# A change to a kernel

A Trainium2 kernel in raw Bass. Each change is traced through the code before it is run; then its result is given, and at the end why.

## The inputs

From the reference program:

~~~python
kernel_name = 'mk_vit_tower_cls_d1_tok_img256_r4_bac19c'
~~~

The reference program's inputs, by name, type and shape:

~~~text
x: float32 [8, 64, 128, 64]
cls_tok: float32 [1, 1, 64]
L0_tok_W: float32 [64, 1152]
L0_attn_WQ: float32 [64, 64]
L0_attn_WK: float32 [64, 64]
L0_attn_WV: float32 [64, 64]
L0_ffn_Wr: float32 [64, 8]
L0_ffn_br: float32 [8]
L0_ffn_W1: float32 [8, 64, 64]
L0_ffn_b1: float32 [8, 64]
L0_ffn_g1: float32 [8, 64]
L0_ffn_be1: float32 [8, 64]
L0_ffn_m1: float32 [8, 64]
L0_ffn_v1: float32 [8, 64]
L0_ffn_W2: float32 [8, 64, 64]
L0_ffn_b2: float32 [8, 64]
L0_ffn_g2: float32 [8, 64]
L0_ffn_be2: float32 [8, 64]
L0_ffn_m2: float32 [8, 64]
L0_ffn_v2: float32 [8, 64]
L0_ffn_Wo: float32 [8, 64, 64]
L0_ffn_bo: float32 [8, 64]
~~~

## The kernel

This version passes the check below. Parts that the changes do not touch are left out, as marked.

~~~python
from contextlib import ExitStack
import numpy as np
import concourse.bass as bass
from concourse import mybir
F32 = mybir.dt.float32
F32R = mybir.dt.float32r
ALU = mybir.AluOpType
ACT = mybir.ActivationFunctionType
AX = mybir.AxisListType.X
NB, C, T, V = 8, 64, 128, 64
D = 64
NTOK = 16
# ... lines 13 to 15 left out
NT = S // 128
# ... lines 17 to 20 left out
NEXP, NPAIR = 8, 4
CH = 512
QG = 4
# ... lines 24 to 36 left out
def tower(nc, x, cls_tok, tok_W, WQ, WK, WV, Wr, br, W1, b1, g1, be1, m1, v1,
          W2, b2, g2, be2, m2, v2, Wo, bo, ident_in, dft_in, out):
    ctx = ExitStack()
    def sb(name, shape, dt=F32):
        return ctx.enter_context(nc.sbuf_tensor(name, shape, dt))
# ... lines 42 to 45 left out
    with ctx:
# ... lines 47 to 52 left out
        xc = sb("xc", [128, NT, D])
        sq = sb("sq", [128, NT, D])
        e32 = [sb(f"e32_{i}", [128, NT, D]) for i in range(2)]
        gwp = sb("gwp", [128, QG, 2, 64])
        pick = sb("pick", [128, NPAIR, 2, D])
        bo2 = sb("bo2", [64, 2, D])
        xc2 = sb("xc2", [128, NT, D])
        e232 = sb("e232", [128, NT, D])
        facc = sb("facc", [128, 1, CH])
        eT = [sb(f"eT{i}", [128, CH]) for i in range(2)]
# ... lines 63 to 66 left out
        PT = [sb(f"PT{g}", [128, 4 * (g + 1), CH]) for g in range(2)]
        PTd = sb("PTd", [128, NT, CH])
        WB = PTd
        UT = sb("UT", [128, CH])
        U2 = [sb("U0", [128, CH]), UT]
# ... lines 72 to 74 left out
        E2T = sb("E2T", [128, NB, CH])
# ... lines 76 to 78 left out
        ident = sb("ident", [128, 128])
# ... lines 80 to 98 left out
        negc2 = sb("negc2", [128, NEXP])
        WrB = sb("WrB", [128, 2 * NEXP])
# ... lines 101 to 105 left out
        s1, c1 = bn_s[:, 0, :], bn_c[:, 0, :]
# ... lines 107 to 112 left out
        st = sb("st", [128, 4, NT])
        st2 = sb("st2", [128, 4, NT])
        pz = sb("pz", [128, 5, QG])
        pzl = sb("pzl", [128, 5, QG])
        cst = sb("cst", [128, 16])
# ... lines 118 to 123 stand in the diff
        ccx = sb("ccx", [8, D])
        e2c = sb("e2c", [8, D])
        e2cT = sb("e2cT", [64, 8])
        h1c = sb("h1c", [128, NPAIR, 8])
        t2c = sb("t2c", [64, NEXP, 8])
# ... lines 129 to 131 left out
        dgs, s2B = Hs[:, 0:CH], Hs[:, CH:CH + NPAIR * D]
        EPs = EP[:, :, :].rearrange("p a n -> p (a n)")
        Wraw = EPs[:, 2496:2496 + NF * C].rearrange("p (f c) -> p f c", c=C)
        turn = EPs[:, 0:2496].rearrange("p (a d) -> p a d", d=D)
        sumO = xc2[:, 0:5, :]
# ... lines 137 to 142 stand in the diff
              [EPs[:, CH * e:CH * e + CH] for e in range(NEXP)]]
        yT = [UT, Z[:, 0:CH]]
        Sp = [pb(f"Sp{i}", [128, 2 * CH]) for i in range(2)]
        PTB = pb("PTB", [128, 2 * CH])
        PTp = [PTB[:, CH * i:CH * i + CH] for i in range(2)]
        MM = pb("MM", [128, 2 * CH])
        M0, M1 = MM[:, 0:CH], MM[:, CH:2 * CH]
        L1p = [[Sp[i][:, CH * c:CH * c + CH] for c in range(2)] for i in range(2)]
# ... lines 151 to 167 left out
        s_ready, negm_done, exp_done, tri_done, p_done, pt_ready, pt_done = (
            sem(n) for n in "s_ready negm_done exp_done tri_done p_done pt_ready pt_done".split())
        u_ready, u_done, o_ready, p0_arg, p0_exp, p0_done, tot_done, rinv_done = (
# ... lines 171 to 174 left out
        n2_sum, n2_mean, n2_cent, n2_sq, n2_ss, n2_var, n2_rstd = (
            sem(n) for n in "n2_sum n2_mean n2_cent n2_sq n2_ss n2_var n2_rstd".split())
        e2_done, facc_done, e2t_ready, e2t_done = (
            sem(n) for n in "e2_done facc_done e2t_ready e2t_done".split())
        passed_pool, passed_dve, passed_pe = (
            sem(n) for n in "passed_pool passed_dve passed_pe".split())
        l1_ready, h1_done, l2_ready, t_done = (
            sem(n) for n in "l1_ready h1_done l2_ready t_done".split())
        l3_ready, y_done, ysum_done, tr_ready, o_done, hw_done = (
            sem(n) for n in "l3_ready y_done ysum_done tr_ready o_done hw_done".split())
        oc_done = sem("oc_done")
        st_out = [sem(f"st_out{i}") for i in range(2)]
        once = {
            "pool_steps": """const_set const_set const_set const_set ag_z gwp_z bo_z wr_z u0_z pick_made pick_made pick_made c_var c_rstd bn_var bn_m bn_rstd bn_scale bn_ms bn_shift
                bn_c2z bn_diag bn_w2
# ... lines 190 to 202 stand in the diff
            engine, = (steps for steps in once.values() if step in steps)
            return [0, *(place + 1 for place, name in enumerate(engine) if name == step)][max(n, 0)]
        def up_to_last(batches):
            return min(batches, NB) if isinstance(batches, int) else batches
        def at(value):
            return max(value, 0) if isinstance(value, int) else value
        def bc(ap, n):
            return ap.unsqueeze(2).to_broadcast([ap.shape[0], ap.shape[1], n])
        def bct(ap, n):
            return ap.unsqueeze(1).to_broadcast([ap.shape[0], n, ap.shape[1]])
        def Hb(b, t0=0, n=NT):
            return H[:, bass.ds(b, 1), t0 * D:(t0 + n) * D].rearrange("p a (t d) -> p (a t) d", d=D)
        def chunks(t):
            if t < QG:
# ... lines 217 to 224 stand in the diff
            return L2p[p % 2 if NPAIR * b + p >= NPAIR * (NB - 1) - 1 else 0]
        def place(t):
            return 2 * (t % QG) + t // QG
        def tile_of(p, down):
            return NT - 1 - p if down else p
        def chunks_at(p, down):
            if not down:
                return chunks(p)
            t = NT - 1 - p
# ... lines 234 to 240 stand in the diff
        @block.sync
        def _(sp):
            sp.dma_start(ident[:, :], ident_in).then_inc(ld_first, 16)
# ... lines 244 to 293 left out
        def _(pool):
# ... lines 295 to 299 left out
            pool.memset(agT[:, :], 0.0).then_inc(pool_steps, 1)
            pool.memset(gwp[:, :, :, :], 0.0).then_inc(pool_steps, 1)
# ... lines 302 to 308 stand in the diff
            pool.tensor_tensor(turn[:, 22:NANG, :], bct(eye2[:, :], NANG - 22), bc(dft[:, 22:NANG], D), ALU.mult).then_inc(turn_high, 1)
            pool.wait_ge(turn_high, 1)
            pool.tensor_copy(pick[0:64, :, :, :], eye2[0:64, 0:NEXP].rearrange("p (a s) -> p a s", s=2)
                             .unsqueeze(3).to_broadcast([64, NPAIR, 2, D])).then_inc(pool_steps, 1)
            for s in range(2):
                pool.tensor_copy(pick[64:128, :, 1 - s, :], eye2[64:128, NEXP + s:2 * NEXP:2]
                                 .unsqueeze(2).to_broadcast([64, NPAIR, D])).then_inc(pool_steps, 1)
            pool.wait_ge(pool_steps, nth("pick_made", 3))
            pool.wait_ge(dve_steps, nth("c_ss", 1))
            pool.tensor_scalar(st[:, 2, 0:1], st[:, 1, 0:1], 1.0 / D, EPS_LN, ALU.mult, ALU.add).then_inc(pool_steps, 1)
# ... lines 319 to 409 left out
            def last_batch(b):
                tri(b, 2, True)
                tri(b, 3, True)
                add_class(b - 1, 1)
                tri(b, 4, True)
# ... lines 415 to 425 stand in the diff
                pool.wait_ge(pv_done, 2 * b + order + 1)
                hb = Hb(b, QG * g, QG)
                pool.tensor_tensor(hb, hb, pv[:, :, :], ALU.add).then_inc(pvs_done, 1)
            def class_h():
                pool.wait_ge(dve_steps, nth("k_a0", 1))
                pool.tensor_tensor(ccx[:, :], v0B[0:8, :], clsS[:, 6:7].to_broadcast([8, D]), ALU.mult).then_inc(pool_steps, 1)
                pool.wait_ge(pool_steps, nth("k_h1", 1))
                pool.tensor_tensor(h2c[:, :], ccx[:, :], c0B[0:8, :], ALU.add).then_inc(pool_steps, 1)
            def class_rstd():
                pool.wait_ge(dve_steps, nth("k_ss", 1))
                pool.tensor_scalar(clsS[:, 10:11], clsS[:, 9:10], 1.0 / D, EPS_LN, ALU.mult, ALU.add).then_inc(pool_steps, 1)
# ... lines 437 to 468 left out
        def _(act):
            def copy(dst, src):
                return act.activation(dst, src, ACT.Copy)
# ... lines 472 to 517 left out
            def expo(b, q, p, down=False):
                act.wait_ge(negm_done, at(8 * b + p + 1))
                act.wait_ge(p_done, at(8 * b + p - 1))
                t = tile_of(p, down)
                n = 128 * t
                act.activation(EP[:, p % 2, n:n + 128], W4[p % 4][:, n:n + 128], ACT.Exp, bias=negm[q][:, t:t + 1],
                               scale=-1.0).then_inc(exp_done, 1)
                if t > 0:
                    act.activation(EP[:, p % 2, 0:n], W4[p % 4][:, 0:n], ACT.Exp, bias=negm[q][:, t:t + 1],
                                   scale=-1.0).then_inc(left_done, 1)
            def pt_copy(b, p, down=False):
                t = tile_of(p, down)
                for i, k0, n in chunks_at(p, down):
                    act.wait_ge(pt_ready, at(NCH * b + i + 1))
                    g, tq = t // QG, t % QG
                    if t in ((QG - 1,) if down else (0, QG)):
                        act.wait_ge(u_ready, at(2 * (b - 1) + g + 1))
                    copy((PTd if down and g else PT[g])[:, k0:k0 + n, 128 * tq:128 * tq + 128],
                         PTp[i % 2][:, 0:128 * n].rearrange("p (k q) -> p k q", q=128)).then_inc(pt_done, 1)
# ... lines 537 to 548 stand in the diff
            def ln2_sq(b):
                act.wait_ge(n2_cent, at(b + 1))
                act.wait_ge(e2t_ready, at(b))
                act.activation(e232[:, :, :], xc2[:, :, :], ACT.Square).then_inc(n2_sq, 1)
            def e2t_copy(b, bank):
                act.wait_ge(e2t_ready, at(b + 1))
# ... lines 555 to 561 stand in the diff
                               bias=c1[:, p:p + 1], scale=s1[:, p:p + 1]).then_inc(h1_done, 2)
            z_copy(0)
            act.wait_ge(pe_steps, nth("bn_T", 1))
            copy(bn[:, :, :, :], M1[:, 320:360].rearrange("p (n l a) -> p n l a", n=5, l=2)).then_inc(act_steps, 1)
            h_copy(0)
            act.wait_ge(pe_steps, nth("c_e0T", 1))
            copy(e0T[:, :], M1[0:64, 3 * D:3 * D + 128]).then_inc(act_steps, 1)
            ln1_sq(0, 0)
            act.wait_ge(pe_steps, nth("bn_rows", 1))
            copy(s2B, Q0[:, 0:NPAIR * D]).then_inc(act_steps, 1)
# ... lines 572 to 588 left out
            def pairs(b, q, y_next=True):
# ... lines 590 to 605 left out
                pt_copy(b, 4)
                sr_copy(b + 1, 1 - q, M1[:, 0:2 * NT])
# ... lines 608 to 615 stand in the diff
                if y_next:
                    h_copy(b + 2)
                pt_copy(b, 6)
                expo(b + 1, 1 - q, 0, not y_next)
# ... lines 620 to 655 left out
                pairs(2 * j + 2, 0)
# ... lines 657 to 678 stand in the diff
            copy(UT[:, :], M1[:, :]).then_inc(u_done, 1)
            pt_copy(b, 4, True)
# ... lines 681 to 715 stand in the diff
            for i in range(NPAIR):
                act.wait_ge(pe_steps, nth("q_bc", i + 1))
                copy(WB[:, 2 * i:2 * i + 2, :], Sp[i % 2][:, :].rearrange("p (e s) -> p e s", e=2)).then_inc(act_steps, 1)
            def y_copy(b):
                act.wait_ge(l3_ready, at(4 * b + 4))
                act.wait_ge(tr_ready, at(b - 1))
                copy(yT[b % 2][:, :], Q0 if b == NB - 1 else M1).then_inc(y_done, 1)
# ... lines 723 to 728 stand in the diff
                    h1_wide(n)
            y_copy(NB - 1)
        @block.vector
        def _(dve):
            dve.wait_ge(ld_first, 32)
            dve.tensor_tensor(eye2[:, :], ident[:, 0:D], ident[:, D:2 * D], ALU.add).then_inc(eye2_done, 1)
            dve.wait_ge(eye2_done, 1)
            dve.tensor_tensor(turn[:, 0:22, :], bct(eye2[:, :], 22), bc(dft[:, 0:22], D), ALU.mult).then_inc(turn_low, 1)
# ... lines 737 to 784 left out
            def mask(b, q, p, down=False):
                dve.wait_ge(tri_done, at(8 * b + p + 1))
                t = tile_of(p, down)
                if t > 0:
                    dve.wait_ge(left_done, at(7 * b + p + (1 if down else 0)))
                n = 128 * (t + 1)
                dve.scalar_tensor_tensor(out=W4[p % 4][:, 0:n], in0=W4[p % 4][:, 0:n], scalar=0.0, in1=EP[:, p % 2, 0:n],
                                         op0=ALU.not_equal, op1=ALU.mult,
                                         accum_out=rsum[q][:, t:t + 1]).then_inc(p_done, 1)
# ... lines 794 to 814 left out
            def o_norm(b, g):
                dve.wait_ge(o_ready, at(2 * b + g + 1))
                dve.wait_ge(h2_done, at(2 * b + g))
                dve.tensor_tensor(ot[:, :, :], M1[:, 0:QG * D].rearrange("p (t d) -> p t d", d=D), bc(pz[:, 3, :], D),
                                  ALU.mult).then_inc(ot_done, 1)
# ... lines 820 to 830 left out
            def ln2_e(b):
                dve.wait_ge(n2_rstd, at(b + 1))
                dve.tensor_tensor(e2tok, xc2[:, :, :].rearrange("p (c i) d -> p c i d", c=2),
                                  st2[:, 3, :].rearrange("p (c i) -> p c i", c=2).unsqueeze(3).to_broadcast([128, 2, QG, D]),
                                  ALU.mult).then_inc(e2_done, 1)
# ... lines 836 to 840 left out
            def class_max():
                dve.wait_ge(pe_steps, nth("k_r0T", 1))
                dve.tensor_reduce(clsS[:, 0:1], M0[0:8, 0:128], AX, ALU.min).then_inc(dve_steps, 1)
                dve.wait_ge(dve_steps, nth("k_max", 1))
                dve.tensor_scalar(clsS[:, 1:2], w00[0:8, 0:1], -SCALE, clsS[:, 0:1], ALU.mult, ALU.min).then_inc(dve_steps, 1)
                dve.wait_ge(dve_steps, nth("k_max2", 1))
                dve.scalar_tensor_tensor(out=clsS[:, 2:3], in0=w00[0:8, 0:1], scalar=SCALE, in1=clsS[:, 1:2],
                                         op0=ALU.mult, op1=ALU.add).then_inc(dve_steps, 1)
            def class_weight():
                dve.wait_ge(act_steps, nth("k_exp", 1))
                dve.scalar_tensor_tensor(out=clsS[:, 4:5], in0=w00[0:8, 0:1], scalar=0.0, in1=clsS[:, 3:4],
                                         op0=ALU.not_equal, op1=ALU.mult).then_inc(dve_steps, 1)
                dve.wait_ge(dve_steps, nth("k_p0", 1))
                dve.tensor_scalar(clsS[:, 5:6], clsS[:, 4:5], EPS_SUM, None, ALU.add).then_inc(dve_steps, 1)
                dve.wait_ge(dve_steps, nth("k_tot", 1))
                dve.reciprocal(clsS[:, 5:6], clsS[:, 5:6]).then_inc(dve_steps, 1)
                dve.wait_ge(dve_steps, nth("k_rc", 1))
                dve.tensor_tensor(clsS[:, 6:7], clsS[:, 4:5], clsS[:, 5:6], ALU.mult).then_inc(dve_steps, 1)
            def class_centre():
                dve.wait_ge(pool_steps, nth("k_h2", 1))
                dve.reduce_sum(clsS[:, 7:8], h2c[:, :], AX).then_inc(dve_steps, 1)
                dve.wait_ge(dve_steps, nth("k_sum", 1))
                dve.tensor_scalar(clsS[:, 8:9], clsS[:, 7:8], -1.0 / D, None, ALU.mult).then_inc(dve_steps, 1)
                dve.wait_ge(dve_steps, nth("k_mean", 1))
                dve.tensor_scalar(ccx[:, :], h2c[:, :], clsS[:, 8:9], None, ALU.add).then_inc(dve_steps, 1)
# ... lines 866 to 945 left out
            def last_ss(name, half):
                dve.wait_ge(act_steps, nth("t_sq" + name, 1))
                dve.reduce_sum(st[:, 1, half], sq[:, half, :], AX).then_inc(dve_steps, 1)
            def last_add(t, pz_, o):
                dve.scalar_tensor_tensor(out=H[:, b, D * t:D * t + D], in0=o, scalar=pz_[:, 3, t % QG:t % QG + 1],
                                         in1=H[:, b, D * t:D * t + D], op0=ALU.mult, op1=ALU.add,
                                         accum_out=st[:, 0, t:t + 1]).then_inc(dve_steps, 1)
            def last_e(c, half):
                dve.wait_ge(pool_steps, nth("t_rstd" + "BA"[c], 1))
                return dve.tensor_tensor(eltok[:, c, :, :], xc[:, half, :], bc(st[:, 3, half], D), ALU.mult)
            A, B = slice(QG, NT), slice(0, QG)
            class_arg(b - 1, 0, 1)
            smax(b, 1, 2, True)
            smax(b, 1, 3, True)
# ... lines 960 to 1029 stand in the diff
            dve.reciprocal(gs9[:, 2, :], gs9[:, 1, :]).then_inc(dve_steps, 1)
            dve.wait_ge(dve_steps, nth("q_rc", 1))
            for r in range(2):
                dve.tensor_tensor(gwp[:, :, r, 0:2 * NEXP].rearrange("p i (c e) -> p i c e", c=2),
                                  gl9[:, 0:NT, :].rearrange("p (i c) e -> p i c e", c=2),
# ... lines 1035 to 1042 stand in the diff
                    dve.wait_ge(l2_ready, at(8 * b + e + 1))
                    dve.wait_ge(l3_ready, at(4 * (b - 1) + p - 3))
                    dve.scalar_tensor_tensor(out=t2[b % 2][e], in0=l2_bank(b, p)[s], scalar=negc2[:, e:e + 1], in1=WB[:, e, :],
                                             op0=ALU.max, op1=ALU.mult).then_inc(t_done, 1)
            def y_sum(b):
                dve.wait_ge(y_done, at(b + 1))
                dve.tensor_tensor(yT[b % 2][:, :], yP[b // (NB - 1)][0], yT[b % 2][:, :], ALU.add).then_inc(ysum_done, 1)
# ... lines 1050 to 1078 left out
        def _(pe):
            ON = dict(start=True, stop=True)
# ... lines 1081 to 1181 left out
            def score(b, q, p, down=False):
# ... lines 1183 to 1192 left out
            def p_turn(b, p, late=0, paired=False, down=False):
                for i, k0, n in chunks_at(p, down):
# ... lines 1195 to 1210 left out
                    for k in range(n):
                        ins = pe.transpose(PTp[i % 2][:, 128 * k:128 * k + 128],
# ... lines 1213 to 1223 stand in the diff
                nk = QG * (g + 1)
                hi = nk if hi is None else hi
                if paired:
                    pe.wait_ge(pt_done, at(NCH * b + (NCH if g else QG)))
# ... lines 1228 to 1230 left out
                elif lo == 0:
                    pe.wait_ge(pt_done, at(NCH * b + (NCH if g else QG)))
                    pe.wait_ge(ot_done, at(2 * b + g))
                    if g == 0:
# ... lines 1235 to 1242 stand in the diff
                                    start=(k < 2), stop=(k >= nk - 2), skip_group_check=True)
# ... lines 1244 to 1250 stand in the diff
            def e2_turn(b, bank, paired=False, e2=e232):
                pe.wait_ge(e2_done, at(b + 1))
                if paired:
                    pe.wait_ge(negm_done, at(8 * (b + 2) + 1))
                for i in range(QG):
                    ins = pe.transpose(bank[:, 128 * i:128 * i + 128], e2[:, 2 * i:2 * i + 2, :], ident[:, :])
                ins.then_inc(e2t_ready, 1)
# ... lines 1258 to 1314 left out
            def layer1(n, free=None):
                b, p = n // NPAIR, n % NPAIR
                pe.wait_ge(e2t_done, b + 1)
# ... lines 1318 to 1328 stand in the diff
                        ins = pe.matmul(l1_bank(n)[64 * s:64 * s + 64, CH * c:CH * c + CH],
                                        W1f[rows, 128 * p + 64 * s:128 * p + 64 * s + 64], E2T[rows, b, :], **ON)
                ins.then_inc(l1_ready, 2)
# ... lines 1332 to 1354 left out
            def pairs(b, q, y_next=True, y_more=True):
# ... lines 1356 to 1381 left out
                p_turn(b, 5, paired=True)
                if y_next:
                    y_piece(b + 2, q, 6)
# ... lines 1385 to 1398 stand in the diff
                if not y_next:
                    pe.wait_ge(dve_steps, nth("bn_bo", 2))
                e2_turn(b - 1, Sp[0] if y_next else M0, paired=y_next)
# ... lines 1402 to 1406 left out
                if y_next:
                    pe.wait_ge(e2t_done, at(b))
# ... lines 1409 to 1417 left out
            def layer2(b, p):
                if b == 0 and p == 0:
                    pe.wait_ge(dve_steps, nth("c_m", 2))
                elif b == 0 and p == 1:
                    pe.wait_ge(dve_steps, nth("q_wbc", 1))
                elif b == 0 and p == 2:
                    pe.wait_ge(t_done, 2)
                else:
# ... lines 1426 to 1432 stand in the diff
                        half = 64 * (1 - s if c else s)
                        ins = pe.matmul(l2_bank(b, p)[c][half:half + 64, :], W2f[rows, p, :], h1[b % 4][rows, c, p, :], **ON)
                        if s == 1:
                            ins.then_inc(l2_ready, 1)
            def layer3(b, j):
                if j == 0 and b == 0:
                    pe.wait_ge(oc_done, 1)
                    pe.wait_ge(dve_steps, nth("q_wbc", 1))
# ... lines 1441 to 1457 left out
            def turn_out(b):
# ... lines 1459 to 1462 left out
                for i in range(QG):
                    ins = pe.transpose(yP[b // (NB - 1)][0][:, 128 * i:128 * i + 128], yT[b % 2][:, 128 * i:128 * i + 128], ident[:, :])
# ... lines 1465 to 1471 stand in the diff
                    rows = slice(64 * r, 64 * r + 64)
                    ins = pe.matmul(L1p[i % 2][r], pick[rows, i, :, :], wT[rows, :], **ON)
                ins.then_inc(pe_steps, 1)
            score(b, 1, 2, True)
# ... lines 1476 to 1493 stand in the diff
            for k in range(NT):
                q0 = 128 * max(0, k - QG)
                top = D if k % 4 in (1, 2) else 0
# ... lines 1497 to 1518 stand in the diff
            for i in range(1, QG):
                ins = pe.matmul(M0[:, D * i:D * i + D], U2[0][:, 128 * i:128 * i + 128], WVT[:, :], **ON)
# ... lines 1521 to 1550 stand in the diff
                for s in range(2):
# ... lines 1552 to 1565 stand in the diff
            pe.wait_ge(act_steps, nth("q_wTc", 1))
            for i in range(QG):
# ... lines 1568 to 1573 stand in the diff
            weight_rows(3)
            pe.wait_ge(t_done, 4)
            pe.wait_ge(pool_steps, nth("c_t", 1))
            for e in range(NEXP):
# ... lines 1578 to 1580 left out
            layer2(0, 3)
            pe.wait_ge(act_steps, nth("c_y", 1))
# ... lines 1583 to 1589 stand in the diff
                layer3(b - 1, 3)
                layer2(b, 1)
                for n in L1_AT[b][0]:
                    layer1(n)
                layer2(b, 2)
                turn_out(b - 1)
                for n in L1_AT[b][1]:
# ... lines 1597 to 1627 left out
~~~

## The check

Each version is built for the chip and then run in the instruction-level simulator with its race detector on. The run must end, and the outputs must be finite and agree with the reference within bounds. A version can fail by a data race, a semaphore race, a deadlock, NaN or inf, wrong values, a read of memory that it has not written, or a refusal by the build. The simulator fills memory that was never written with NaN and refuses most reads of bytes that still belong to an earlier tile.

## Change 1, to the kernel above

~~~diff
--- before.py
+++ after.py
@@ -118,6 +118,7 @@
         gl9 = sb("gl9", [128, 9, NEXP])
         gw9 = sb("gw9", [128, 9, NEXP])
         gs9 = sb("gs9", [128, 3, 9])
+        glx = sb("glx", [128, 2, NT * NEXP])
         f64 = sb("f64", [64, 128])
         clsS = sb("clsS", [8, 16])
         h2c = sb("h2c", [8, D])
@@ -137,6 +138,7 @@
         wT = EPs[:, 0:CH]
         wTc = EPs[0:NEXP, CH:CH + 128]
         e2tok = e232[:, :, :].rearrange("p (i c) d -> p c i d", c=2)
+        XT = eT
         eltok = e32[0][:, :, :].rearrange("p (i c) d -> p c i d", c=2)
         O32 = [xc, xc2]
         t2 = [[(G[e // 2] if e < 4 else SN[:, (e - 4) // 2, :])[:, CH * (e % 2):CH * (e % 2) + CH] for e in range(NEXP)],
@@ -190,13 +192,13 @@
                 k_h1 k_h2 k_var k_rstd t_varA t_rstdA t_varB t_rstdB c_t""".split(),
             "act_steps": """c_sq a_copied a_copied a_copied a_copied bn_Tc c_e0Tc
                 bn_row bn_neg bn_neg bn_neg bn_neg bn_c2 bn_c2 c_ag c_ag c_vecc c_vecc
-                k_exp t_uac t_ubc k_sq t_sqA t_sqB k_eTc q_cmc q_exp q_wTa q_wTc q_bcc q_bcc q_bcc q_bcc c_y""".split(),
+                k_exp t_uac t_ubc t_sqA k_sq q_x6c t_sqB q_x7c q_cmc q_cmc q_exp q_wTa q_wTc q_bcc q_bcc q_bcc q_bcc c_y""".split(),
             "dve_steps": """c_sum c_mean c_cent wef_done wef_done wef_done c_ss c_e0 c_w00p c_w00
-                bn_bo bn_bo k_max k_max2 k_neg k_p0 k_tot k_rc k_a0 k_sum k_mean k_cent
-                t_hA t_hA t_hA t_hA t_meanA t_centA t_hB t_hB t_hB t_ssA t_hB t_meanB t_centB k_ss t_ssB k_e2 t_e c_hs c_ha c_h1
-                q_lga q_lgb q_mx q_sub c_m c_m q_sum q_rc q_w q_w q_wc q_wTd q_wbc""".split(),
-            "pe_steps": """a_ready bn_T c_e0T bn_rows c_vec q_bo k_r0T t_ua t_ub t_oa t_ob k_eT c_l1 q_lf q_lg c_l2
-                q_wT q_bc q_wb q_bc q_bc q_bc c_l3 c_tr""".split(),
+                bn_bo bn_bo k_max k_max2 k_neg k_p0 k_tot k_rc k_a0
+                t_hA t_hA t_hA t_hA t_meanA t_centA k_sum k_mean k_cent t_hB t_hB t_hB t_hB t_meanB t_centB k_ss t_ssA t_ssB k_e2
+                q_lga q_x q_add q_x q_add q_mx q_sub t_e q_sum q_rc q_w q_w q_wc c_hs c_ha c_h1 q_wTd c_m c_m q_wbc""".split(),
+            "pe_steps": """a_ready bn_T c_e0T bn_rows c_vec q_bo k_r0T t_ua t_ub t_oa t_ob q_x6 q_x7 k_eT q_lg q_lc c_l1
+                q_wT c_l2 q_bc q_wb q_bc q_bc q_bc c_l3 c_tr""".split(),
         }
         pool_steps, act_steps, dve_steps, pe_steps = (sem(engine) for engine in once)
         def nth(step, n):
@@ -217,8 +219,7 @@
                 return [(t, 0, t + 1)]
             return [(QG + 2 * (t - QG), 0, QG), (QG + 2 * (t - QG) + 1, QG, t - QG + 1)]
         NCH = 12
-        L1_AT = {b: (range(10 + 3 * b, 12 + 3 * b), range(12 + 3 * b, 13 + 3 * b)) for b in range(1, 5)}
-        L1_AT.update({5: (range(25, 27), range(27, 29)), 6: (range(29, 31), range(31, 32)), 7: ((), ())})
+        L1_AT = {b: (range(11 + 3 * b, 13 + 3 * b), range(13 + 3 * b, 14 + 3 * b)) if b < NB - 1 else ((), ()) for b in range(1, NB)}
         def l2_bank(b, p):
             if (b, p) == (0, 1):
                 return yP[0]
@@ -234,7 +235,11 @@
             if t >= QG:
                 return [(2 * p, 0, QG), (2 * p + 1, QG, t - QG + 1)]
             return [(QG + p, 0, t + 1)]
-        NMID = 5
+        NMID = 4
+        L1_ORDER = [0, 1, 2, 3, 5, 7, 4, 6, *range(8, 32)]
+        def l1_bank_free(n):
+            seen = [m for m in L1_ORDER[NMID:L1_ORDER.index(n)] if m % 2 == n % 2]
+            return 2 * L1_ORDER.index(seen[-1]) + 2 if seen else 0
         def l1_bank(n):
             return PTB if n < NMID else Sp[n % 2]
         block = ctx.enter_context(nc.Block())
@@ -302,7 +307,7 @@
             pool.memset(bo2[:, :, :], 0.0).then_inc(pool_steps, 1)
             pool.wait_ge(pool_steps, nth("bo_z", 1))
             pool.memset(WrB[:, :], 0.0).then_inc(pool_steps, 1)
-            pool.memset(U2[0][:, 0:128], 0.0).then_inc(pool_steps, 1)
+            pool.memset(PT[0][:, 1, 0:128], 0.0).then_inc(pool_steps, 1)
             pool.memset(facc[:, :, :], 0.0).then_inc(facc_done, 1)
             pool.wait_ge(ld_first, 32)
             pool.wait_ge(eye2_done, 1)
@@ -415,11 +420,11 @@
                 add_tokens(b - 1, 1)
                 tri(b, 5, True)
                 add_up(b, 1, pz, 0)
+                class_h()
                 tri(b, 6, True)
                 tri(b, 7, True)
+                add_up(b, 0, pzl, 1)
                 ln2_rstd(b - 1)
-                class_h()
-                add_up(b, 0, pzl, 1)
             def add_up(b, g, pz_, order):
                 pool.wait_ge(a0_done, 2 * b + order + 1)
                 pool.tensor_tensor(pv[:, :, :], bc(pz_[:, 4, :], D), bct(v0B[:, :], QG), ALU.mult).then_inc(pv_done, 1)
@@ -537,12 +542,7 @@
             def u_copy(b, g):
                 act.wait_ge(u_ready, at(2 * b + g + 1))
                 act.wait_ge(o_ready, at(2 * b + g - 1))
-                if g == 0:
-                    act.wait_ge(pool_steps, nth("u0_z", 1))
-                    copy(U2[0][0:64, :], M1[0:64, :]).then_inc(u_done, 1)
-                    copy(U2[0][64:128, 128:CH], M1[64:128, 128:CH]).then_inc(u_done, 1)
-                else:
-                    copy(U2[1][:, :], M1[:, :]).then_inc(u_done, 1)
+                copy(U2[g][:, :], M1[:, :]).then_inc(u_done, 1)
             def class_exp(b, g):
                 act.wait_ge(p0_arg, at(2 * b + g + 1))
                 act.activation(pz[:, 1, :], pz[:, 0, :], ACT.Exp).then_inc(p0_exp, 1)
@@ -555,7 +555,7 @@
                 copy(E2T[:, bass.ds(b, 1), :], bank[:, 0:CH].unsqueeze(1)).then_inc(e2t_done, 1)
             def h1_wide(n):
                 b, p = n // NPAIR, n % NPAIR
-                act.wait_ge(l1_ready, 2 * n + 2)
+                act.wait_ge(l1_ready, 2 * L1_ORDER.index(n) + 2)
                 if b > 3:
                     act.wait_ge(l2_ready, 8 * (b - 4) + 2 * p + 2)
                 act.activation(h1[b % 4][:, :, p, :], l1_bank(n)[:, :].rearrange("p (c s) -> p c s", c=2), ACT.Relu,
@@ -608,8 +608,6 @@
                 expo(b, q, 6)
                 pt_copy(b, 5)
                 expo(b, q, 7)
-                if not y_next:
-                    h1_wide(1)
                 if y_next:
                     z_copy(b + 2)
                 u_copy(b, 0)
@@ -657,22 +655,25 @@
             pairs(NB - 3, 1)
             pairs(NB - 2, 0, y_next=False)
             b = NB - 1
+            A, B = slice(QG, NT), slice(0, QG)
             def last_sq(name, half):
                 act.wait_ge(dve_steps, nth("t_cent" + name, 1))
                 act.activation(sq[:, half, :], xc[:, half, :], ACT.Square).then_inc(act_steps, 1)
             class_exp(b - 1, 1)
             pt_copy(b, 0, True)
+            expo(b, 1, 2, True)
             pt_copy(b, 1, True)
-            expo(b, 1, 2, True)
             expo(b, 1, 3, True)
             u_copy(b - 1, 1)
-            h1_wide(2)
+            h1_wide(1)
+            act.wait_ge(dve_steps, nth("k_neg", 1))
+            act.activation(clsS[:, 3:4], clsS[:, 2:3], ACT.Exp).then_inc(act_steps, 1)
             pt_copy(b, 2, True)
+            expo(b, 1, 4, True)
             pt_copy(b, 3, True)
-            expo(b, 1, 4, True)
             expo(b, 1, 5, True)
             class_exp(b, 0)
-            h1_wide(3)
+            h1_wide(2)
             ln2_sq(b - 1)
             act.wait_ge(u_ready, 2 * b + 1)
             act.wait_ge(o_ready, 2 * b)
@@ -681,35 +682,35 @@
             expo(b, 1, 6, True)
             pt_copy(b, 5, True)
             expo(b, 1, 7, True)
-            act.wait_ge(dve_steps, nth("k_neg", 1))
-            act.activation(clsS[:, 3:4], clsS[:, 2:3], ACT.Exp).then_inc(act_steps, 1)
             act.wait_ge(p0_arg, 2 * b + 2)
             act.activation(pzl[:, 1, :], pzl[:, 0, :], ACT.Exp).then_inc(p0_exp, 1)
-            h1_wide(4)
+            h1_wide(3)
             pt_copy(b, 6, True)
+            pt_copy(b, 7, True)
             act.wait_ge(pe_steps, nth("t_ua", 1))
             copy(U2[0][:, 128:CH], M0[:, 128:CH]).then_inc(act_steps, 1)
-            pt_copy(b, 7, True)
             act.wait_ge(pe_steps, nth("t_ub", 1))
-            copy(U2[0][0:64, 0:128], Sp[0][0:64, 0:128]).then_inc(act_steps, 1)
-            h1_wide(5)
+            copy(U2[0][:, 0:128], Sp[0][:, 0:128]).then_inc(act_steps, 1)
+            last_sq("A", A)
             act.wait_ge(dve_steps, nth("k_cent", 1))
             act.activation(e2c[:, :], ccx[:, :], ACT.Square).then_inc(act_steps, 1)
-            last_sq("A", slice(QG, NT))
-            e2t_copy(b - 1, M1)
-            last_sq("B", slice(0, QG))
-            h1_wide(6)
+            h1_wide(5)
+            act.wait_ge(pe_steps, nth("q_x6", 1))
+            copy(XT[0][:, :], PTp[0][:, :]).then_inc(act_steps, 1)
+            last_sq("B", B)
+            act.wait_ge(pe_steps, nth("q_x7", 1))
+            copy(XT[1][:, :], M1[:, :]).then_inc(act_steps, 1)
+            h1_wide(7)
             act.wait_ge(pe_steps, nth("k_eT", 1))
             copy(e2cT[:, :], PTp[0][0:64, 128:136]).then_inc(act_steps, 1)
             copy(f64[:, :], PTp[0][0:64, 144:272]).then_inc(act_steps, 1)
-            h1_wide(7)
+            h1_wide(4)
+            h1_wide(6)
             h1_wide(8)
-            e2t_copy(b, M1)
-            h1_wide(9)
             act.wait_ge(dve_steps, nth("q_sub", 1))
             act.activation(gl9[:, :, :], gl9[:, :, :], ACT.Exp).then_inc(act_steps, 1)
+            h1_wide(9)
             h1_wide(10)
-            h1_wide(11)
             act.wait_ge(pe_steps, nth("q_wT", 1))
             copy(wT[:, 0:256], M0[:, 0:256]).then_inc(act_steps, 1)
             copy(wTc[:, :], M0[0:NEXP, 256:384]).then_inc(act_steps, 1)
@@ -723,6 +724,9 @@
             act.wait_ge(pe_steps, nth("c_l3", 1))
             copy(yTc[:, :], M1[0:64, 128:136]).then_inc(act_steps, 1)
             h1_wide(12)
+            act.wait_ge(e2t_ready, NB)
+            copy(E2T[:, NB - 2:NB, :], Sp[1][:, :].rearrange("p (b s) -> p b s", b=2)).then_inc(e2t_done, 2)
+            h1_wide(13)
             for b in range(1, NB):
                 y_copy(b - 1)
                 for n in (*L1_AT[b][0], *L1_AT[b][1]):
@@ -960,70 +964,67 @@
             mask(b, 1, 2, True)
             p0_rest(b - 1, 0, 1)
             mask(b, 1, 3, True)
+            class_max()
             smax(b, 1, 4, True)
             smax(b, 1, 5, True)
-            o_norm(b - 1, 1)
             class_arg(b, 1, 1, 0)
             mask(b, 1, 4, True)
+            o_norm(b - 1, 1)
+            mask(b, 1, 5, True)
             ln2_centre(b - 1)
-            mask(b, 1, 5, True)
-            class_max()
             smax(b, 1, 6, True)
             p0_rest(b, 1, 1, 0)
+            class_weight()
             smax(b, 1, 7, True)
             class_arg(b, 1, 0, 1, pzl)
+            mask(b, 1, 6, True)
             ln2_ss(b - 1)
-            mask(b, 1, 6, True)
-            class_weight()
             mask(b, 1, 7, True)
             p0_rest(b, 1, 0, 1, pzl)
-            class_centre()
             dve.wait_ge(pvs_done, 2 * b + 1)
             dve.wait_ge(o_ready, 2 * b + 1)
             for t in range(QG, NT):
                 last_add(t, pz, M1[:, D * (t - QG):D * (t - QG) + D])
             dve.wait_ge(dve_steps, nth("t_hA", QG))
             last_centre("A", A)
-            ln2_e(b - 1)
+            class_centre()
             dve.wait_ge(pvs_done, 2 * b + 2)
             dve.wait_ge(pe_steps, nth("t_oa", 1))
             for t in range(1, QG):
                 last_add(t, pzl, M0[:, D * t:D * t + D])
-            last_ss("A", A)
             dve.wait_ge(pe_steps, nth("t_ob", 1))
             last_add(0, pzl, Sp[0][:, CH:CH + D])
             dve.wait_ge(dve_steps, nth("t_hB", QG))
             last_centre("B", B)
             class_ss()
+            last_ss("A", A)
             last_ss("B", B)
             dve.wait_ge(pool_steps, nth("k_rstd", 1))
             dve.tensor_scalar(e2c[:, :], ccx[:, :], clsS[:, 11:12], None, ALU.mult).then_inc(dve_steps, 1)
-            dve.wait_ge(e2t_done, NB - 1)
-            dve.wait_ge(facc_done, NB - 1)
-            dve.tensor_tensor(facc[:, 0, :], facc[:, 0, :], E2T[:, b - 1, :], ALU.add).then_inc(facc_done, 1)
-            last_e(1, A).then_inc(dve_steps, 1)
-            dve.wait_ge(pe_steps, nth("c_l1", 1))
-            dve.tensor_tensor(h1c[:, :, :], PTp[1][:, 352:384].rearrange("p (a n) -> p a n", n=8), bc(s1, 8), ALU.mult).then_inc(dve_steps, 1)
-            dve.wait_ge(dve_steps, nth("c_hs", 1))
-            dve.tensor_tensor(h1c[:, :, :], h1c[:, :, :], bc(c1, 8), ALU.add).then_inc(dve_steps, 1)
-            dve.wait_ge(dve_steps, nth("c_ha", 1))
-            dve.tensor_scalar(h1c[:, :, :], h1c[:, :, :], 0.0, None, ALU.max).then_inc(dve_steps, 1)
-            last_e(0, B).then_inc(e2_done, 1)
-            dve.wait_ge(pe_steps, nth("q_lf", 1))
+            ln2_e(b - 1)
+            def router_part(i, logits, rstd):
+                dve.tensor_tensor(glx[:, i, :].rearrange("p (i c e) -> p i c e", i=QG, c=2),
+                                  logits.rearrange("p (c i e) -> p i c e", i=QG, c=2),
+                                  rstd.rearrange("p (c i) -> p i c", c=2).unsqueeze(3).to_broadcast([128, QG, 2, NEXP]),
+                                  ALU.mult).then_inc(dve_steps, 1)
+            def router_add(i):
+                dve.scalar_tensor_tensor(out=gl9[:, 0:NT, :], in0=glx[:, i, :].rearrange("p (t e) -> p t e", e=NEXP),
+                                         scalar=1.0 / NB, in1=gl9[:, 0:NT, :], op0=ALU.mult, op1=ALU.add).then_inc(dve_steps, 1)
+            dve.wait_ge(pe_steps, nth("q_lc", 1))
             dve.scalar_tensor_tensor(out=gl9[:, :, :], in0=M0[:, 0:72].rearrange("p (t e) -> p t e", e=NEXP), scalar=1.0 / NB,
                                      in1=bct(brB[:, :], 9), op0=ALU.mult, op1=ALU.add).then_inc(dve_steps, 1)
-            dve.wait_ge(pe_steps, nth("q_lg", 1))
-            dve.wait_ge(dve_steps, nth("q_lga", 1))
-            dve.scalar_tensor_tensor(out=gl9[:, 0:NT, :], in0=M0[:, 0:64].rearrange("p (t e) -> p t e", e=NEXP),
-                                     scalar=1.0 / NB, in1=gl9[:, 0:NT, :], op0=ALU.mult, op1=ALU.add).then_inc(dve_steps, 1)
-            dve.wait_ge(dve_steps, nth("q_lgb", 1))
+            router_part(0, M0[:, 128:192], st2[:, 3, :])
+            dve.wait_ge(dve_steps, nth("q_x", 1))
+            router_add(0)
+            dve.wait_ge(pool_steps, nth("t_rstdB", 1))
+            router_part(1, M1[:, 0:64], st[:, 3, :])
+            dve.wait_ge(dve_steps, nth("q_x", 2))
+            router_add(1)
+            dve.wait_ge(dve_steps, nth("q_add", 2))
             dve.reduce_max(gs9[:, 0, :], gl9[:, :, :], AX).then_inc(dve_steps, 1)
             dve.wait_ge(dve_steps, nth("q_mx", 1))
             dve.tensor_tensor(gl9[:, :, :], gl9[:, :, :], bc(gs9[:, 0, :], NEXP), ALU.subtract).then_inc(dve_steps, 1)
-            dve.wait_ge(pe_steps, nth("c_l2", 1))
-            for s in range(2):
-                dve.tensor_tensor(t2c[:, s:NEXP:2, :], (PTp[s][0:64, 0:32]).rearrange("p (a n) -> p a n", n=8),
-                                  bc(negc2[0:64, s:NEXP:2], 8), ALU.max).then_inc(dve_steps, 1)
+            last_e(1, A).then_inc(dve_steps, 1)
             dve.wait_ge(act_steps, nth("q_exp", 1))
             dve.reduce_sum(gs9[:, 1, :], gl9[:, :, :], AX).then_inc(dve_steps, 1)
             dve.wait_ge(dve_steps, nth("q_sum", 1))
@@ -1035,8 +1036,19 @@
                                   gs9[:, 2, 0:NT].rearrange("p (i c) -> p i c", c=2).unsqueeze(3).to_broadcast([128, QG, 2, NEXP]),
                                   ALU.mult).then_inc(dve_steps, 1)
             dve.tensor_tensor(gw9[:, NT:NT + 1, :], gl9[:, NT:NT + 1, :], bc(gs9[:, 2, NT:NT + 1], NEXP), ALU.mult).then_inc(dve_steps, 1)
+            dve.wait_ge(pe_steps, nth("c_l1", 1))
+            dve.tensor_tensor(h1c[:, :, :], PTp[1][:, 352:384].rearrange("p (a n) -> p a n", n=8), bc(s1, 8), ALU.mult).then_inc(dve_steps, 1)
+            dve.wait_ge(dve_steps, nth("c_hs", 1))
+            dve.tensor_tensor(h1c[:, :, :], h1c[:, :, :], bc(c1, 8), ALU.add).then_inc(dve_steps, 1)
+            dve.wait_ge(dve_steps, nth("c_ha", 1))
+            dve.tensor_scalar(h1c[:, :, :], h1c[:, :, :], 0.0, None, ALU.max).then_inc(dve_steps, 1)
             dve.wait_ge(pe_steps, nth("q_wT", 1))
             dve.tensor_copy(wT[:, 256:CH], M1[:, 0:256]).then_inc(dve_steps, 1)
+            dve.wait_ge(pe_steps, nth("c_l2", 1))
+            for s in range(2):
+                dve.tensor_tensor(t2c[:, s:NEXP:2, :], (PTp[s][0:64, 0:32]).rearrange("p (a n) -> p a n", n=8),
+                                  bc(negc2[0:64, s:NEXP:2], 8), ALU.max).then_inc(dve_steps, 1)
+            last_e(0, B).then_inc(e2_done, 1)
             def gated(b, p):
                 for s in range(2):
                     e = 2 * p + s
@@ -1213,11 +1225,11 @@
                                            W4[p % 4][:, 128 * (k0 + k):128 * (k0 + k) + 128], ident[:, :])
                     ins.then_inc(pt_ready, 1)
             def u_last(tiles, bank, lo):
-                products = [(k, max(lo, 128 * k)) for k in range(tiles)]
+                products = [(k, max(lo, 128 * k if k != 1 else 0)) for k in range(max(tiles, 2))]
                 for k, q0 in products:
                     top = D if k in (1, 2) else 0
                     ins = pe.matmul(bank[top:top + D, q0:max(lo + 128, CH if lo else 128)], e32[1][:, place(k), :],
-                                    PT[0][:, k, q0:max(lo + 128, CH if lo else 128)], start=(k < 2), stop=(k >= tiles - 2),
+                                    PT[0][:, k, q0:max(lo + 128, CH if lo else 128)], start=(k < 2), stop=(k >= len(products) - 2),
                                     skip_group_check=True)
                 ins.then_inc(pe_steps, 1)
             def u_group(b, q, g, lo=0, hi=None, paired=False):
@@ -1235,8 +1247,10 @@
                         pe.wait_ge(g0_done, up_to_last(b + 2))
                     else:
                         pe.wait_ge(e2t_done, at(b))
+                if g == 0 and lo == 0:
+                    pe.wait_ge(pool_steps, nth("u0_z", 1))
                 for k in range(lo, hi):
-                    q0 = 128 * max(0, k - QG * g)
+                    q0 = 128 * max(0, k - QG * g) if (g, k) != (0, 1) else 0
                     top = D if k % 4 in (1, 2) else 0
                     half = slice(top, top + D)
                     ins = pe.matmul(M1[half, q0:CH], e32[q][:, place(k), :], PT[g][:, k, q0:CH],
@@ -1244,7 +1258,7 @@
                 if hi == nk:
                     ins.then_inc(u_ready, 1)
             def o_group(b, g):
-                pe.wait_ge(u_done, at(3 * b + g + 2))
+                pe.wait_ge(u_done, at(2 * b + g + 1))
                 for i in range(QG):
                     ins = pe.matmul(M1[:, D * i:D * i + D], U2[g][:, 128 * i:128 * i + 128], WVT[:, :], **ON)
                 ins.then_inc(o_ready, 1)
@@ -1318,11 +1332,13 @@
                 if n < NMID:
                     pe.wait_ge(pt_done, free)
                 else:
-                    pe.wait_ge(h1_done, 2 * n - 2)
+                    pe.wait_ge(h1_done, l1_bank_free(n))
+                if n == 4:
+                    pe.wait_ge(dve_steps, nth("t_hB", QG))
                 if n == 12:
                     pe.wait_ge(act_steps, nth("q_bcc", 3))
                 if n == 13:
-                    pe.wait_ge(act_steps, nth("q_bcc", 4))
+                    pe.wait_ge(e2t_done, NB)
                 for s in range(2):
                     for c in range(2):
                         rows = slice(64 * c, 64 * c + 64)
@@ -1385,14 +1401,10 @@
                 u_group(b, q, 0, paired=True)
                 if y_next:
                     y_piece(b + 2, q, 7)
-                else:
-                    layer1(1, NCH * b + 8)
                 score(b + 1, 1 - q, 0, not y_next)
                 score(b + 1, 1 - q, 1, not y_next)
                 if y_next:
                     z_turn(b + 2)
-                else:
-                    pe.wait_ge(h1_done, 4)
                 p_turn(b, 6, paired=True)
                 o_group(b, 0)
                 p_turn(b, 7, paired=True)
@@ -1426,7 +1438,7 @@
                     pe.wait_ge(t_done, at(8 * b + 2 * p - (2 if NPAIR * b + p >= NPAIR * (NB - 1) - 1 else 0)))
                 if (b, p) == (NB - 2, 3):
                     pe.wait_ge(h1_done, 8 * (NB - 1) + 6)
-                pe.wait_ge(h1_done, 8 * b + 2 * p + 2)
+                pe.wait_ge(h1_done, 2 * L1_ORDER.index(NPAIR * b + p) + 2)
                 for c in range(2):
                     for s in range(2):
                         rows = slice(64 * s, 64 * s + 64)
@@ -1465,7 +1477,7 @@
                 ins.then_inc(tr_ready, 1)
             def weight_rows(i):
                 if i < 2:
-                    pe.wait_ge(h1_done, 22 + 2 * i)
+                    pe.wait_ge(h1_done, l1_bank_free(12 + i))
                 else:
                     pe.wait_ge(act_steps, nth("q_bcc", i - 1))
                 for r in range(2):
@@ -1476,18 +1488,18 @@
             score(b, 1, 3, True)
             p_turn(b, 0, paired=True, down=True)
             p_turn(b, 1, paired=True, down=True)
-            u_group(b - 1, 0, 1, paired=True)
-            layer1(2, NCH * b + 4)
-            score(b, 1, 4, True)
-            score(b, 1, 5, True)
-            pe.wait_ge(h1_done, 6)
-            p_turn(b, 2, paired=True, down=True)
-            p_turn(b, 3, paired=True, down=True)
             pe.wait_ge(r0_done, NB)
             pe.wait_ge(e2t_done, b - 1)
             pe.transpose(M0[0:8, 0:128], r0min[:, :], ident[:, :]).then_inc(pe_steps, 1)
+            u_group(b - 1, 0, 1, paired=True)
+            layer1(1, NCH * b + 4)
+            score(b, 1, 4, True)
+            score(b, 1, 5, True)
+            pe.wait_ge(h1_done, 4)
+            p_turn(b, 2, paired=True, down=True)
             o_group(b - 1, 1)
-            layer1(3, NCH * b + 8)
+            p_turn(b, 3, paired=True, down=True)
+            layer1(2, NCH * b + 8)
             score(b, 1, 6, True)
             score(b, 1, 7, True)
             pe.wait_ge(ot_done, 2 * b)
@@ -1497,22 +1509,21 @@
                 ins = pe.matmul(M1[top:top + D, q0:CH], e32[1][:, place(k), :], PTd[:, k, q0:CH],
                                 start=(k < 2), stop=(k >= NT - 2), skip_group_check=True)
             ins.then_inc(u_ready, 1)
-            pe.wait_ge(h1_done, 8)
+            pe.wait_ge(h1_done, 6)
             p_turn(b, 4, paired=True, down=True)
             p_turn(b, 5, paired=True, down=True)
-            pe.wait_ge(u_done, 3 * b + 1)
+            pe.wait_ge(u_done, 2 * b + 1)
             for i in range(QG):
                 ins = pe.matmul(M1[:, D * i:D * i + D], UT[:, 128 * i:128 * i + 128], WVT[:, :], **ON)
             ins.then_inc(o_ready, 1)
-            layer1(4, NCH * b + 10)
-            pe.wait_ge(h1_done, 10)
+            layer1(3, NCH * b + 10)
+            pe.wait_ge(h1_done, 8)
             p_turn(b, 6, paired=True, down=True)
-            pe.wait_ge(negm_done, 8 * NB)
-            layer1(5)
             pe.wait_ge(pt_done, NCH * b + 11)
             pe.wait_ge(dve_steps, nth("k_max", 1))
             u_last(QG, M0, 128)
             p_turn(b, 7, paired=True, down=True)
+            pe.wait_ge(negm_done, 8 * NB)
             pe.wait_ge(pt_done, NCH * NB)
             u_last(1, Sp[0], 0)
             pe.wait_ge(act_steps, nth("t_uac", 1))
@@ -1521,30 +1532,44 @@
             ins.then_inc(pe_steps, 1)
             pe.wait_ge(act_steps, nth("t_ubc", 1))
             pe.matmul(Sp[0][:, CH:CH + D], U2[0][:, 0:128], WVT[:, :], **ON).then_inc(pe_steps, 1)
-            pe.wait_ge(dve_steps, nth("t_hA", QG))
-            e2_turn(b - 1, M1)
-            pe.wait_ge(dve_steps, nth("t_hB", QG))
-            layer1(6)
+            layer1(5)
+            def x_turn(x, bank):
+                for i in range(QG):
+                    ins = pe.transpose(bank[:, 128 * i:128 * i + 128], x[:, 2 * i:2 * i + 2, :], ident[:, :])
+                ins.then_inc(pe_steps, 1)
+            pe.wait_ge(n2_cent, b)
+            x_turn(xc2, PTp[0])
+            layer1(7)
+            pe.wait_ge(dve_steps, nth("t_centB", 1))
+            x_turn(xc, M1)
+            layer1(4)
+            pe.wait_ge(act_steps, nth("q_x6c", 1))
+            pe.wait_ge(facc_done, NB - 1)
+            for i in range(QG):
+                pe.matmul(M0[:, 16 * i:16 * i + 16], facc[:, 0, 128 * i:128 * i + 128], WrB[:, :], **ON)
+            for i in range(QG):
+                pe.matmul(M0[:, 128 + 16 * i:144 + 16 * i], XT[0][:, 128 * i:128 * i + 128], WrB[:, :], **ON)
             pe.wait_ge(dve_steps, nth("k_e2", 1))
             pe.transpose(PTp[0][0:64, 128:136], e2c[:, :], ident[0:8, 0:8])
             pe.matmul(PTp[0][0:64, 144:272], e2c[:, :], onesf[0:8, 0:128], **ON).then_inc(pe_steps, 1)
-            layer1(7)
-            pe.wait_ge(act_steps, nth("q_cmc", 1))
+            pe.wait_ge(act_steps, nth("q_x7c", 1))
+            for i in range(QG):
+                ins = pe.matmul(M1[:, 16 * i:16 * i + 16], XT[1][:, 128 * i:128 * i + 128], WrB[:, :], **ON)
+            ins.then_inc(pe_steps, 1)
+            pe.wait_ge(act_steps, nth("q_cmc", 2))
+            pe.matmul(M0[:, 64:72], f64[:, :], WrB[0:64, 0:NEXP], **ON).then_inc(pe_steps, 1)
+            layer1(6)
             for p in range(NPAIR):
                 ins = pe.matmul(PTp[1][:, 352 + 8 * p:360 + 8 * p], W1f[0:64, 128 * p:128 * p + 128], e2cT[:, :], **ON)
             ins.then_inc(pe_steps, 1)
             layer1(8)
-            pe.wait_ge(facc_done, NB)
+            layer1(9)
+            layer1(10)
+            pe.wait_ge(dve_steps, nth("q_w", 2))
             for i in range(QG):
-                pe.matmul(M0[:, 16 * i:16 * i + 16], facc[:, 0, 128 * i:128 * i + 128], WrB[:, :], **ON)
-            pe.matmul(M0[:, 64:72], f64[:, :], WrB[0:64, 0:NEXP], **ON).then_inc(pe_steps, 1)
-            e2_turn(b, M1, e2=e32[0])
-            layer1(9)
-            pe.wait_ge(e2t_done, NB)
-            pe.wait_ge(dve_steps, nth("q_lga", 1))
-            for i in range(QG):
-                ins = pe.matmul(M0[:, 16 * i:16 * i + 16], E2T[:, b, 128 * i:128 * i + 128], WrB[:, :], **ON)
-            ins.then_inc(pe_steps, 1)
+                pe.transpose((M0, M1)[i // 2][:, 128 * (i % 2):128 * (i % 2) + 128], gwp[:, i, :, :], ident[:, :])
+            pe.wait_ge(dve_steps, nth("q_wc", 1))
+            pe.transpose(M0[0:NEXP, 256:384], gw9[:, NT, :], ident[:, :]).then_inc(pe_steps, 1)
             pe.wait_ge(pool_steps, nth("bn_w2", 1))
             pe.wait_ge(dve_steps, nth("c_h1", 1))
             for p in range(NPAIR):
@@ -1552,14 +1577,6 @@
                     rows = slice(64 * s, 64 * s + 64)
                     ins = pe.matmul(PTp[s][0:64, 8 * p:8 * p + 8], W2f[rows, p, :], h1c[rows, p, :], **ON)
             ins.then_inc(pe_steps, 1)
-            layer1(10)
-            layer1(11)
-            layer2(0, 0)
-            pe.wait_ge(dve_steps, nth("q_w", 2))
-            for i in range(QG):
-                pe.transpose((M0, M1)[i // 2][:, 128 * (i % 2):128 * (i % 2) + 128], gwp[:, i, :, :], ident[:, :])
-            pe.wait_ge(dve_steps, nth("q_wc", 1))
-            pe.transpose(M0[0:NEXP, 256:384], gw9[:, NT, :], ident[:, :]).then_inc(pe_steps, 1)
             pe.wait_ge(act_steps, nth("q_wTa", 1))
             pe.wait_ge(dve_steps, nth("q_wTd", 1))
             weight_rows(0)
@@ -1568,6 +1585,7 @@
                 pe.matmul(M0[:, 128 * i:128 * i + 128], wT[0:64, 128 * i:128 * i + 128], bo2[:, :, :], **ON)
             pe.matmul(M1[:, 0:D], wTc[:, :], bo2[0:NEXP, 0, :], **ON).then_inc(pe_steps, 1)
             weight_rows(1)
+            layer2(0, 0)
             layer2(0, 1)
             weight_rows(2)
             layer2(0, 2)
@@ -1583,7 +1601,14 @@
             pe.transpose(M1[0:8, 192:192 + D], yTc[:, :], ident[0:64, 0:64]).then_inc(pe_steps, 1)
             layer1(12)
             layer3(0, 0)
+            pe.wait_ge(act_steps, nth("q_bcc", 4))
+            pe.wait_ge(e2_done, NB)
+            for c, e2 in enumerate((e232, e32[0])):
+                for i in range(QG):
+                    ins = pe.transpose(L1p[1][c][:, 128 * i:128 * i + 128], e2[:, 2 * i:2 * i + 2, :], ident[:, :])
+            ins.then_inc(e2t_ready, 2)
             layer3(0, 1)
+            layer1(13)
             for b in range(1, NB):
                 layer2(b, 0)
                 layer3(b - 1, 2)
~~~

### Trace

1. Hunks, in order.
   - New SBUF `glx`; `XT = eT`.
   - The step lists of `act_steps`, `dve_steps` and `pe_steps` are reordered.
   - `L1_AT` moves from 10+3b to 11+3b. `NMID` goes from 5 to 4, with new `L1_ORDER` and `l1_bank_free`.
   - Pool: the `u0_z` memset now targets `PT[0][:, 1, 0:128]`, and `class_h` moves before `tri(b, 6)`.
   - Act: `u_copy` becomes one copy, `h1_wide` waits by order index, the last batch is reordered, and one copy of `Sp[1]` fills two E2T batches.
   - DVE: the last batch is reordered, with `router_part` and `router_add` added.
   - PE: `u_last` and `u_group` widen k=1, `o_group` counts 2 per batch, `layer1` waits on `l1_bank_free`, `weight_rows` likewise, `x_turn` is added, and the layer1 calls are rearranged.

2. Does widening k=1 read unwritten bytes? For t=0, `chunks` gives (0,0,1), so `pt_copy` writes only k=0 in columns 0:128. For t=1 the columns are 128:256. So `PT[0][:, 1, 0:128]` keeps the memset zero, and PE waits for `nth("u0_z", 1)` when g=0 and lo=0. In `u_group` g=0, k=0 starts the upper half and k=1 the lower half, both over 0:512. In `u_last(1, Sp[0], 0)` the products are k=0 and k=1, both 0:128, so all 128 partitions are written before `copy(U2[0][:, 0:128], ...)`. The zero tile closes this one.

3. Does the u_done count agree? `u_copy` now adds 1 per g, so batches 0 to 6 give 14 and the UT copy of batch 7 gives 15. The wait is `2 * b + 1` = 15, and `o_group(6, 1)` waits 14. Both agree.

4. Do the step lists match issue order?
   - Act's tail: k_exp, t_uac, t_ubc, t_sqA, k_sq, q_x6c, t_sqB, q_x7c, q_cmc twice, q_exp, q_wTa, q_wTc. The calls come in that order.
   - DVE: `class_max`, `class_weight`, four `last_add` for A, centre A, `class_centre`, three plus one for B, centre B, `class_ss`, ssA, ssB, k_e2, q_lga, q_x, q_add, q_x, q_add, q_mx, q_sub, t_e, q_sum, and so on. They match.
   - PE: q_x6, q_x7, k_eT, q_lg, q_lc, c_l1, q_wT, c_l2, q_bc. They match.

5. Can the moved `class_h` block Pool for ever? It needs k_a0 from `class_weight`, which needs k_exp. Act issues that after `h1_wide(1)`, on k_neg from `class_max`, which needs k_r0T. PE issues k_r0T before score 4. The producer of `r0_done` is in lines left out. None of the visible links needs `tri(b, 6)`, so no visible cycle arises.

6. PTB hand-over for layer1 n<4. `layer1(1, NCH*b+4)` follows p=0 and p=1, which are chunks 0 to 3, so 4 copies. `layer1(2, ... + 8)` follows chunks 4 to 7. `layer1(3, ... + 10)` follows 8 and 9. After each, PE waits h1_done 4, 6, 8 before the next `p_turn`. The counts fit, given index 0 in the lines left out.

7. Sp hand-over, with `L1_ORDER` = 0,1,2,3,5,7,4,6,8,9,10,11,12,...
   - n=5: no earlier odd entry, so 0.
   - n=7: index(5)=4, so 10. n=4: 0, plus the t_hB wait.
   - n=6: index(4)=6, so 14. n=8: index(6)=7, so 16.
   - n=9: index(7)=5, so 12. n=10: index(8)=8, so 18.
   
   Act issues 5, 7, 4, 6, 8, 9, 10 in that order and PE likewise, so these waits are met.

8. New PSUM uses: is a bank shared by two engines at once? `x_turn(xc2, PTp[0])` follows the full pt_done wait. `e2c` goes to PTp[0] after q_x6c. `x_turn(xc, M1)` follows t_centB, which is after DVE's M1 reads. M0 is rewritten after `layer1(4)` has waited for t_hB, and DVE reads M0 only after q_lc, PE's last M0 write there. M1 is rewritten after q_x7c. The Trainium skill's PSUM page asks for ordering by bank and quadrant, and these waits give it.

9. Is every layer1 index issued? The loop over b from 1 takes `L1_AT[1]` = 14,15 and 16, and `L1_AT[6]` = 29,30 and 31. So 0 to 13 must be explicit. Act after the change: 0 (left out), 1, 2, 3, 5, 7, 4, 6, 8, 9, 10, then 12 and 13. `h1_wide(11)` is removed and not re-added. From `h1_wide(10)` through the q_wT copies, the four q_bcc copies, `y_copy`'s definition, c_l3 and `h1_wide(12)` every Act line is printed. On PE `layer1(10)` moved up, while `layer1(11)` is deleted with no replacement in the printed lines. Only the short body of the c_t matmul loop is left out there, and that comes after `weight_rows(3)`.

10. What does the missing index do? Each h1_wide adds 2 to h1_done. After `h1_wide(10)` eleven have run: 22.
   - `weight_rows(0)`: `l1_bank_free(12)`, last even entry 10 at index 10, gives 22. Met.
   - `weight_rows(1)`: `l1_bank_free(13)`, last odd entry 11 at index 11, gives 24.
   
   Act's next h1 is `h1_wide(12)`. Before it Act runs the four q_bcc copies, the second of which waits `nth("q_bc", 2)`, incremented at the end of `weight_rows(1)`. PE waits for Act and Act waits for PE.

11. Could anything else raise h1_done to 24? Its increments are `then_inc(h1_done, 2)` in `h1_wide`, and no printed line adds others. The one unseen early call is index 0, already counted: `h1_wide(1)` waits l1_ready 4, and PE's `wait_ge(h1_done, 4)` after `layer1(1)` needs two. Past this point the shortage would bite again: `h1_wide(12)` wants l1_ready 26, while layer1 0 to 10 and 12 give 24, and `layer1(13)` waits for an e2t copy that Act issues only after `h1_wide(12)`.

12. Weighing. The stall at `weight_rows(1)` holds on every schedule, since both queues are held in program order. The memory moves checked before it close, and a possible race in unseen lines ranks below it. The forecast is a deadlock, PE at h1_done >= 24 against Act at the second q_bc.

Verdict before the run: it deadlocks (chance of passing: 4 in 100).

### Result

The version deadlocked.

~~~text
DeadlockException: Deadlock detected!
simulate(): machine quiescent with 17 timeline(s) still parked — deadlock:
  Core 0: PE waits for ACT, ACT waits for PE.
  The program has branches, so an instruction said to be still to come may never run.
  Core 0: PE is stuck at I-4233 (Matmult, kernel.py:1485): h1_done (Sem173) is 22 and must be >= 24. ACT I-1468 (Activation, kernel.py:561) would add 2, but comes 5 instructions after I-1460, where ACT is stuck; 19 more instructions would add to it.
  Core 0: ACT is stuck at I-1460 (Activation, kernel.py:476): pe_steps (Sem188) is 21 and must be >= 22. PE I-4234 (Matmult, kernel.py:1485) would add 1, but comes 1 instruction after I-4233, where PE is stuck; 4 more instructions would add to it.
  Core 0: DVE is stuck at I-2445 (EventSemaphore, just before kernel.py:1057): l2_ready (Sem174) is 0
~~~

## Trying a fix

Steps 9 and 10 found it: index 11 is dropped on both engines. PE stands at `h1_done` 22, needing 24, in `weight_rows(1)`; ACT stands at `pe_steps` 21, needing 22, at the second `q_bc` copy. DVE's `l2_ready` 0 follows. Both calls must return before `weight_rows(1)`.

~~~diff
--- before.py
+++ after.py
@@ -712,4 +712,5 @@
             h1_wide(9)
             h1_wide(10)
+            h1_wide(11)
             act.wait_ge(pe_steps, nth("q_wT", 1))
             copy(wT[:, 0:256], M0[:, 0:256]).then_inc(act_steps, 1)
@@ -1566,4 +1567,5 @@
             layer1(9)
             layer1(10)
+            layer1(11)
             pe.wait_ge(dve_steps, nth("q_w", 2))
             for i in range(QG):
~~~

`layer1(11)` waits `h1_done` 20, which `h1_wide(9)` supplies, and raises `l1_ready` to 24 for `h1_wide(11)`. That gives `weight_rows(1)` its 24; later, `h1_wide(12)` finds 26. On PE and ACT the order matches `L1_ORDER`, and 14 to 31 come from `L1_AT`. The main risk is a race or an aliased buffer hidden by the stall, since the layout of `h1` and some waits are left out. Passing is likelier than not. Chance of passing: 77 in 100.

The patched version passed the check.

The pass confirms that index 11 was the shortage, and the check found no second fault behind the stall; the patched version was not run on a chip. The patch cures it and keeps the reordering, but the `q_wT` transposes and copies now queue behind index 11. "must return before `weight_rows(1)`" is too strong: it holds for `L1_ORDER` as written. Listing 11 after 13, with its two calls placed to match, would lower the wait of `weight_rows(1)` to 20, but that was not run. Neither hunk was run alone.

## Why change 1 failed

The rule comes from the code: a wait is met only if enough increments exist that are not queued, on their own engine, behind a wait for an increment that the waiter issues only after its own wait. Before the change, `h1_wide(11)` ran ahead of the `q_wT` copies, so the same demand was met. A chip would hang too; the Trainium skill's page on debugging hangs lists unsatisfiable semaphore waits as a cause.

The trace in hindsight. Steps 9, 10 and 11 decide the case, and they hold. The message also bears out step 11: I-1468 plus "19 more instructions" makes 20 further increments, which are indices 12 to 31 with no 11. Step 11's later shortage was not reached; in the patched version `h1_wide(12)` wants 26 and gets it. Step 5 rested on the unseen producer of `r0_done`, and step 6 on an unseen index 0; the failing run got past both places. The accesses that step 8 ordered come before the stall, and the message reports no race among them; the accesses behind the stall were first run in the patched version, which passed.

To carry over. When a change renumbers work split between explicit calls and a range table, list every index issued on each engine and check that the set is complete. Then recompute each wait derived from the order list against the increments that the other engine can reach without waiting for what the waiter issues only after its own wait.
